# A change to a kernel

A Trainium2 kernel in raw Bass. Each change is traced through the code before it is run; then its result is given, and at the end why.

## The inputs

The reference program's inputs, by name, type and shape:

~~~text
x: float32 [32, 128, 128]
ctx_1024: float32 [32, 128, 128]
mask_1x1xSxS2_ik0: int32 [1, 1, 128, 128]
L0_attn_Wq: float32 [128, 128]
L0_attn_bq: float32 [128]
L0_attn_Wk: float32 [32, 128]
L0_attn_bk: float32 [32]
L0_attn_Wv: float32 [32, 128]
L0_attn_bv: float32 [32]
L0_attn_Wo: float32 [128, 128]
L0_attn_bo: float32 [128]
L0_xattn_w_q: float32 [128, 128]
L0_xattn_b_q: float32 [128]
L0_xattn_w_k: float32 [128, 128]
L0_xattn_b_k: float32 [128]
L0_xattn_w_v: float32 [128, 128]
L0_xattn_b_v: float32 [128]
L0_xattn_w_o: float32 [128, 128]
L0_xattn_b_o: float32 [128]
L0_ffn_sg_w: float32 [256, 128]
L0_ffn_su_w: float32 [256, 128]
L0_ffn_sd_w: float32 [128, 256]
L0_ffn_router_w: float32 [8, 128]
L0_ffn_routing_bias: float32 [8]
L0_ffn_wg: float32 [8, 256, 128]
L0_ffn_wu: float32 [8, 256, 128]
L0_ffn_wd: float32 [8, 128, 256]
L1_attn_Wq: float32 [1024, 128]
L1_attn_Wk: float32 [1024, 128]
L1_attn_Wv: float32 [1024, 128]
L1_attn_Wo: float32 [128, 1024]
L1_attn_rel_bias: float32 [32, 16]
L1_xattn_Wq: float32 [128, 128]
L1_xattn_bq: float32 [128]
L1_xattn_Wk: float32 [128, 128]
L1_xattn_bk: float32 [128]
L1_xattn_Wv: float32 [128, 128]
L1_xattn_bv: float32 [128]
L1_xattn_Wo: float32 [128, 128]
L1_xattn_bo: float32 [128]
L1_ffn_router_w: float32 [128, 8]
L1_ffn_w1: float32 [8, 128, 128]
L1_ffn_w2: float32 [8, 128, 128]
L1_ffn_shared_gate_up: float32 [128, 256]
L1_ffn_shared_down: float32 [128, 128]
L1_ffn_shared_gate_w: float32 [128, 1]
~~~

## The kernel

This version passes the check below. Parts that the changes do not touch are left out, as marked.

~~~python
from contextlib import ExitStack
import numpy as np
import concourse.bass as bass
from concourse import mybir
ALU = mybir.AluOpType
ACT = mybir.ActivationFunctionType
AX = mybir.AxisListType
F32 = mybir.dt.float32
F32R = mybir.dt.float32r
BF16 = mybir.dt.bfloat16
I32 = mybir.dt.int32
B, S, D = 32, 128, 128
H, HD = 16, 8
G = 2
NG = B // G
GT = G * S
RING = 4
UNITS = 4
HU = H // UNITS
PARTS = 3
WINDOWS = ((0, PARTS), (1, PARTS), (2, PARTS))
ROWS = sum(hi - lo for lo, hi in WINDOWS) * HD
HALVES = 2
HH = H // HALVES
BASE = 64
TILE = 32
SHIFT = 2
FA, SA, LA, MA, VA = 5, 4, 3, 3, 3
EPS = 1e-5
# ... lines 30 to 32 left out
        self.reg, self.k = reg, k
    def batch(self, mul, add=0):
        if self.reg is None:
            return self.k * mul + add
        return self.reg * (self.STEPS * mul) + (self.k * mul + add)
    def group(self, mul, add=0):
        if self.reg is None:
            return (self.k // G) * mul + add
        return self.reg * (self.STEPS // G * mul) + ((self.k // G) * mul + add)
    def turn(self, mul, add=0, ahead=0):
# ... lines 43 to 47 left out
    def has(self, lo, hi):
        return self.reg is not None or lo <= self.k <= hi
def need(engine, semaphore, value):
    if isinstance(value, int) and value <= 0:
        return
    engine.wait_ge(semaphore, value)
def apart(engine, t, turns):
    if t.reg is not None:
        engine.sem_inc(turns, 1)
class Semaphores:
    def __init__(self, nc):
        self.nc, self.made = nc, []
    def stage(self, name):
        def sem(label):
            self.made.append(self.nc.alloc_semaphore(f"{name}_{label}"))
            return self.made[-1]
# ... lines 64 to 79 left out
def steps(engine, emit, first, loop_from, loop_to, last):
    for k in range(first, loop_from):
        emit(At(None, k))
    with engine.Fori(0, (loop_to - loop_from) // At.STEPS) as i:
        for k in range(loop_from, loop_from + At.STEPS):
            emit(At(i, k))
    for k in range(loop_to, last + 1):
        emit(At(None, k))
class Prepare:
# ... lines 89 to 91 left out
        self.splits, self.folds, self.by_rel = splits, folds, by_rel
# ... lines 93 to 100 left out
    def load(self, nc, sp, step, of_steps, late, loaded, lo_made):
        pieces = self.pieces(late)
        if late and pieces and step == 0:
            sp.wait_ge(lo_made, 1)
        each = -(-len(pieces) // of_steps)
        for staging, source in pieces[step * each:(step + 1) * each]:
# ... lines 107 to 113 stand in the diff
        for h in range(KVH):
            sp.dma_start(bias[:, h % 2, h // 2, :], bass.AP(by_rel_dram, h * S * RELS + S - 1, [[RELS - 1, S], [1, S]])).then_inc(bias_loaded, 16)
        sp.wait_ge(bias_loaded, 16 * KVH)
    def on_act(self, nc, act, i, early_loaded, late_loaded, hi_made):
# ... lines 118 to 121 left out
        staging, _, hi, _ = self.splits[i]
        nc.scalar.copy(hi[:], staging[:]).then_inc(hi_made, 1)
    def on_pool(self, nc, pool, early_loaded, hi_made, lo_made, fold_step):
        def lo_of(i):
            staging, _, hi, lo = self.splits[i]
            pool.wait_ge(hi_made, i + 1)
            nc.gpsimd.tensor_tensor(lo[:], staging[:], hi[:].bitcast(F32), ALU.subtract).then_inc(lo_made, 1)
        early = range(min(self.LATE, len(self.splits)))
        for i in early:
            lo_of(i)
        count = 0
        if self.folds:
            pool.wait_ge(early_loaded, 16 * len(self.pieces(False)))
        for staging, _, halves, total, factor in self.folds:
            nc.gpsimd.tensor_tensor(halves[:], staging[:, 0:2], staging[:, 2:4], ALU.add).then_inc(fold_step, 1)
            pool.wait_ge(fold_step, count + 1)
            nc.gpsimd.tensor_tensor(halves[:, 0, :], halves[:, 0, :], halves[:, 1, :], ALU.add).then_inc(fold_step, 1)
            pool.wait_ge(fold_step, count + 2)
            nc.gpsimd.tensor_scalar(total[:], halves[:, 0, :], factor, 0.0, ALU.mult, ALU.add).then_inc(fold_step, 1)
            count += 3
            pool.wait_ge(fold_step, count)
# ... lines 143 to 175 stand in the diff
    with ExitStack() as ctx:
        def sb(label, shape, dt=F32):
            return ctx.enter_context(nc.sbuf_tensor(f"{name}_{label}", shape, dt))
        def psum(label, shape, dt=F32):
            return ctx.enter_context(nc.psum_tensor(f"{name}_{label}", shape, dt))
# ... lines 181 to 198 left out
        qk_dram = [nc.dram_tensor(f"{name}_qk_parts{p}", (2, PARTS, D, GT), BF16) for p in range(RING)]
# ... lines 200 to 215 left out
            drop_k = sb("drop_k", [S, S], BF16)
            qm = sb("qm", [D, GT])
# ... lines 218 to 226 stand in the diff
        by_rel_stored, bias_loaded = sem("by_rel_stored"), sem("bias_loaded")
        xn_ready = sem("xn_ready")
        xnT_made = sem("xnT_made")
        xnT_ready = sem("xnT_ready")
        kv_loaded = [sem(f"kv_loaded{p}") for p in range(RING)]
# ... lines 232 to 237 left out
        qk_placed = [sem(f"qk_placed{p}") for p in range(RING)]
# ... lines 239 to 256 left out
        x_done = sem("x_done")
        stats_taken = sem("stats_taken")
# ... lines 259 to 265 stand in the diff
            return (t.k // G + ahead) % RING
        def rows_of(half, n):
            return slice(half * BASE, half * BASE + n)
        def heads_of(u):
            half, first = u % HALVES, u // HALVES * HU
            return half, range(first, first + HU)
        @block.sync
        def _(sp):
# ... lines 274 to 282 left out
            def emit(t):
                if t.k % 2 == 0 and t.has(-2 * LA, 2 * NG - 2 - 2 * LA):
# ... lines 285 to 289 left out
                    row = 0
                    for lo, hi in WINDOWS:
                        n = (hi - lo) * HD
                        for half in range(HALVES):
                            source = bass.AP(qk_dram[p], half * HH * GT, [[H * GT, n], [(PARTS + lo) * D * GT, 2], [1, HH * GT]])
# ... lines 295 to 304 left out
                if kv_src is not None and t.k % 2 == 0 and t.has(-2 * FA, 2 * NG - 4 - 2 * FA):
# ... lines 306 to 310 left out
                    sp.dma_start(kvT[p][:], kv_src[:, bass.ds(t.group(GT, (FA + 1) * GT), GT)]).then_inc(kv_loaded[p], 16)
# ... lines 312 to 320 left out
                if t.reg is None and LOOP_TO + 4 <= t.k < LOOP_TO + 7:
                    prepare.load(nc, sp, t.k - LOOP_TO - 4, 3, True, prep_late, prep_lo)
                if prepare.by_rel is not None and t.reg is None and t.k == LOOP_TO:
                    prepare.spread_bias(sp, by_rel_stored)
                if prepare.by_rel is not None and t.k == LAST:
                    prepare.load_bias(sp, by_rel_stored, bias_loaded)
# ... lines 327 to 333 stand in the diff
                need(pool, qk_stored[slot(t, FA) % 2], t.pair(16, FA))
                apart(pool, t, turns_pool)
                for c in range(2):
                    pool.wait_ge(qk_ready, t.group(2, FA * 2 + c + 1))
                    apart(pool, t, turns_pool)
                    full = qk_full[:, c, :]
                    hi, mid, lo = (made[:, c, r if c == 0 else PARTS - 1 - r] for r in range(PARTS))
                    def did(ins):
# ... lines 342 to 344 left out
                        pool.wait_ge(split_step, t.group(SPLITS, FA * SPLITS + a))
# ... lines 346 to 354 left out
            def emit(t):
                even = t.k % 2 == 0
                if even and t.has(-2 * FA, 2 * NG - 2 - 2 * FA):
                    split(t)
                    if t.k == -2 * FA:
                        pool.wait_ge(loaded, 16 * LOADS)
# ... lines 361 to 373 stand in the diff
                dve.wait_ge(loaded, 16 * LOADS)
                nc.vector.tensor_scalar(keep[:], mask_in[:], 0.0, None, ALU.not_equal).then_inc(mask_step, 1)
# ... lines 376 to 380 left out
                nc.vector.tensor_scalar(keep[:], keep[:], -1.0, 1e30, ALU.add, ALU.mult).then_inc(mask_step, 1)
                dve.wait_ge(mask_step, 6)
                nc.vector.tensor_scalar(drop_q[:], keep[:, 0, :], row_any[:, 0:1], None, ALU.mult).then_inc(mask_step, 1)
# ... lines 384 to 390 stand in the diff
                last.then_inc(xn_ready, 1)
                if t.k == FIRST:
                    for p in range(RING):
                        nc.vector.memset(V[p][:], 1.0).then_inc(v_filled, 1)
            def maxima(t, u):
                if t.has(-MA, B - MA - 1):
# ... lines 397 to 399 left out
                    half, heads = heads_of(u)
                    nc.vector.tensor_reduce(neg_max[:, half, heads.start:heads.stop], ps_max[:, u % 2, :].rearrange("q (h k) -> q h k", h=HU),
                                            AX.X, ALU.max, negate=True).then_inc(max_taken, 1)
            def emit(t):
                odd = t.k % 2 == 1
                maxima(t, 0)
                maxima(t, 1)
                if t.has(2, B + 1):
# ... lines 408 to 410 left out
                    nc.vector.tensor_tensor(xb, ps_out[:, 1, :], xb, ALU.add).then_inc(x_done, 1)
                maxima(t, 2)
                if t.has(1, B):
# ... lines 414 to 417 left out
                    nc.vector.tensor_tensor(o_tok[:], o_spread[:, :, 0:HD], recip[:].unsqueeze(2).to_broadcast([S, H, HD]), ALU.mult).then_inc(o_ready, 1)
                maxima(t, 3)
                if t.has(-MA, B - MA - 1):
# ... lines 421 to 423 left out
                    dve.wait_ge(shift_hi, t.batch(1, MA + 1))
                    nc.vector.tensor_tensor(shift[:, :, 1, :], neg_max[:], shift[:, :, 0, :], ALU.subtract).then_inc(shift_ready, 1)
# ... lines 426 to 434 stand in the diff
            act.wait_ge(qk_loaded, 64)
            def exp_unit(t, u):
                act.wait_ge(exp_scored, t.batch(UNITS, u + 1))
                need(act, pv_done, t.batch(UNITS, -UNITS + u + 1))
                half, heads = heads_of(u ^ 1)
                nc.scalar.activation(E[:, half, heads.start:heads.stop, :], ps_exp[:, u % 2, :].rearrange("k (h q) -> k h q", h=HU), ACT.Exp,
                                     scale=scale).then_inc(exp_done, 1)
            def emit(t):
                now, nxt, prev = t.has(0, B - 1), t.has(1 - MA, B - MA), t.has(1, B)
# ... lines 444 to 488 left out
        def _(pe):
# ... lines 490 to 526 left out
            def values(t, u):
                p, j = (t.k - 1) // G % RING, (t.k - 1) % G
                half, heads = heads_of(u ^ 1)
# ... lines 530 to 583 left out
            def emit(t):
                even = t.k % 2 == 0
                now, nxt, prev = t.has(0, B - 1), t.has(1 - MA, B - MA), t.has(1, B)
                front = even and t.has(-2 * FA, 2 * NG - 2 - 2 * FA)
                for u in range(UNITS):
                    scores(t, u)
                    if prev and u < 2:
                        values(t, 2 * u)
                        values(t, 2 * u + 1)
                    if u == 0 and nxt:
                        turn_shift(t)
                    if u == 1 and t.has(2, B + 1):
                        output(t)
                    if u == 1 and front:
                        transpose_x(t)
                    if u == 2 and prev:
                        turn_spread(t)
                    if u == 2 and front:
                        project_qk(t)
                if not even and t.has(1 - 2 * VA, 2 * NG - 1 - 2 * VA):
                    project_v(t)
                if prev:
                    turn_o(t)
            steps(pe, emit, FIRST, LOOP_FROM, LOOP_TO, LAST)
KVH, WD = 4, 64
# ... lines 609 to 615 stand in the diff
            return ctx.enter_context(nc.sbuf_tensor(f"{name}_{label}", shape, dt))
        def psum(label, shape):
            return ctx.enter_context(nc.psum_tensor(f"{name}_{label}", shape, F32))
# ... lines 619 to 633 left out
        ps_pT = psum("ps_pT", [S, KVH, S])
        ps_o = psum("ps_o", [128, 4, S])
# ... lines 636 to 642 stand in the diff
        recip_ready, probs_ready = sem("recip_ready"), sem("probs_ready")
# ... lines 644 to 661 stand in the diff
                last.then_inc(xn_ready, 1)
            def emit(t):
                even = t.k % 2 == 0
                if t.has(-1, B - 2):
# ... lines 666 to 669 left out
                    nc.vector.tensor_tensor(probs[:], E[:], recip[:].unsqueeze(2).to_broadcast([S, KVH, S]), ALU.mult).then_inc(probs_ready, 1)
                if t.has(-2, B - 3):
                    dve.wait_ge(scored, t.batch(1, 3))
                    need(dve, exp_done, t.batch(1, 2))
                    nc.vector.tensor_tensor(scores[:], ps_scores[:, :, 0:2 * S].rearrange("q r (j k) -> q r j k", j=2), bias[:], ALU.add).then_inc(biased, 1)
# ... lines 675 to 682 left out
                if t.has(0, B - 1):
                    dve.wait_ge(y_made, t.batch(1, 1))
                    xb = row(x_sb, t.batch(1, 0))
                    nc.vector.tensor_tensor(xb, ps_xy[:, GT:GT + D], xb, ALU.add).then_inc(x_done, 1)
# ... lines 687 to 693 stand in the diff
            def emit(t):
                now = t.has(0, B - 1)
                front = t.k % 2 == 0 and t.has(-4, 2 * NG - 6)
# ... lines 697 to 723 left out
        def _(pe):
            def emit(t):
                even = t.k % 2 == 0
# ... lines 727 to 780 left out
MG = 4
NMG = B // MG
MT = MG * S
EXP = 8
SLOTS = 16
# ... lines 786 to 791 left out
    def uses(self, mul, add=0):
        k = self.k // 2 + add
        return mul * k if self.reg is None else self.reg * mul + mul * k
def pair_steps(engine, emit, first, loop_from, loop_to, last):
# ... lines 796 to 798 left out
        for k in range(loop_from, loop_from + 2):
            emit(Turn(i, k))
# ... lines 801 to 807 stand in the diff
    n_up = sum(up for _, up in chunks)
    UPS = 3 if n_up == C else 1
    GATES = 2 if n_up == C else 3
    HB = 3 if n_up == C else 6
    LAG = HB // 3 + 2
    with ExitStack() as ctx:
        def sb(label, shape, dt=F32, stack=ctx):
            return stack.enter_context(nc.sbuf_tensor(f"{name}_{label}", shape, dt))
# ... lines 816 to 824 left out
        with ExitStack() as front:
# ... lines 826 to 840 left out
            combine = fsb("combine", [S, B, SLOTS])
            combineT = fsb("combineT", [128, 4, S])
            ps_xT = front.enter_context(nc.psum_tensor(f"{name}_ps_xT", [D, 2, MT], F32))
# ... lines 844 to 850 stand in the diff
            cT_made, cT_ready, cT_stored = sem("cT_made"), sem("cT_ready"), sem("cT_stored")
            turns_pool = sem("turns_front")
            block = front.enter_context(nc.Block())
            FIRST, LAST, LOOP_FROM, LOOP_TO = -1, NMG, 1, NMG - 1
            @block.sync
            def _(sp):
# ... lines 857 to 859 left out
                sp.dma_start(cT_dram.rearrange("(q b) e t -> (b e) q t", q=4), combineT[:]).then_inc(cT_stored, 16)
                sp.wait_ge(cT_stored, 16)
# ... lines 862 to 868 stand in the diff
                        pool.wait_ge(xnT_ready, t.batch(1, 2))
                        apart(pool, t, turns_pool)
                        tokens = bass.ds(t.batch(MT), MT)
                        nc.gpsimd.tensor_tensor(xl[:, tokens], xnT[t.k % 2][:], xh[:, tokens].bitcast(F32), ALU.subtract).then_inc(xl_ready, 1)
# ... lines 873 to 883 stand in the diff
                        last.then_inc(xn_ready, 1)
                pair_steps(dve, emit, FIRST, LOOP_FROM, LOOP_TO, LAST)
                step = 0
                def did(ins, semaphore=route_step):
                    nonlocal step
                    step += semaphore is route_step
# ... lines 890 to 895 left out
                dve.wait_ge(logits_made, NMG + 1)
# ... lines 897 to 907 left out
                for choice in range(2):
                    source = (probs, others)[choice]
# ... lines 910 to 929 left out
                def emit(t):
                    if t.has(0, NMG - 1):
                        act.wait_ge(xT_made, t.batch(1, 1))
                        need(act, logits_made, t.batch(1, 0))
                        need(act, xl_ready, t.batch(1, 0))
                        nc.scalar.copy(xh[:, bass.ds(t.batch(MT), MT)], ps_xT[:, t.k % 2, :])
                        nc.scalar.copy(xnT[t.k % 2][:], ps_xT[:, t.k % 2, :]).then_inc(xnT_ready, 1)
# ... lines 937 to 946 left out
            def _(pe):
                pe.wait_ge(small_loaded, 48)
                pe.sem_inc(logits_made, 1)
                def emit(t):
                    if t.has(0, NMG - 1):
                        pe.wait_ge(xn_ready, t.batch(1, 1))
                        need(pe, xnT_ready, t.batch(1, 0))
                        for j in range(MG):
                            last = nc.tensor.transpose(ps_xT[:, t.k % 2, j * S:(j + 1) * S], xn[t.k % 2][:, j, :], ident[:])
                        last.then_inc(xT_made, 1)
                    if t.has(1, NMG):
                        pe.wait_ge(xnT_ready, t.batch(1, 1))
                        for j in range(MG):
                            last = nc.tensor.matmul(ps_logits[:, bass.ds(t.batch(MG, j - MG), 1), :].rearrange("s a e -> s (a e)"),
                                                    xnT[(t.k - 1) % 2][:, j * S:(j + 1) * S], router[:], start=True, stop=True)
                        last.then_inc(logits_made, 1)
                pair_steps(pe, emit, FIRST, LOOP_FROM, LOOP_TO, LAST)
                pe.wait_ge(combined, 1 if sigmoid_top2 else 2)
# ... lines 965 to 967 left out
        def psum(label, shape):
            return ctx.enter_context(nc.psum_tensor(f"{name}_{label}", shape, F32))
# ... lines 970 to 978 left out
        ps_tok = psum("ps_tok", [S, MG, D])
        turns_sp = sem("turns_sp")
        gate_made, up_made = sem("gate_made"), sem("up_made")
# ... lines 982 to 995 stand in the diff
            return sum(x <= c for x in of)
        def wait_lo(engine, t, c, group=0):
# ... lines 998 to 1003 left out
        def _(sp):
            def emit(t):
                if t.has(0, NMG - 2):
                    p = (t.k + 1) % 2
                    if both:
                        need(sp, weighted, t.batch(len(both)))
                        apart(sp, t, turns_sp)
                    need(sp, hidden_ready, t.batch(C))
                    apart(sp, t, turns_sp)
                    load_share(sp, p, t.batch(MG, MG))
# ... lines 1014 to 1023 stand in the diff
                            pool.wait_ge(share_loaded[t.k % 2], t.uses(16, 1))
                        pool.wait_ge(act_ready, t.batch(C, c + 1))
                        need(pool, hidden_ready, t.batch(C, c + 1 - 2))
                        nc.gpsimd.tensor_tensor(as_group(shared_out[c % 2][:]), as_group(act_out[b][:]), share[t.k % 2][:, :, row, :],
                                                ALU.mult).then_inc(weighted, 1)
                    if c in lo_by_pool:
                        pool.wait_ge(hi_ready, t.batch(C, c + 1))
                        need(pool, down_done, t.batch(C, c + 1 - HB))
                        nc.gpsimd.tensor_tensor(hidden_lo[b][:], hidden[b][:], hidden_hi[b][:].bitcast(F32), ALU.subtract).then_inc(lo_pool, 1)
            pair_steps(pool, emit, FIRST, LOOP_FROM, LOOP_TO, LAST)
        @block.vector
        def _(dve):
            dve.sem_inc(x_added, 1)
            def make_hidden(t, c):
                row, up = chunks[c]
# ... lines 1039 to 1041 left out
                else:
                    wait_lo(dve, t, c - HB + C, -1)
# ... lines 1044 to 1052 left out
                else:
                    if c == 0:
                        dve.wait_ge(share_loaded[t.k % 2], t.uses(16, 1))
                    dve.wait_ge(act_ready, t.batch(C, c + 1))
                    nc.vector.tensor_tensor(as_group(hidden[b][:]), as_group(act_out[b][:]), share[t.k % 2][:, :, row, :],
                                            ALU.mult).then_inc(hidden_ready, 1)
            def take_lo(t, c, group=0):
                if c in lo_by_dve:
                    b = buffer(t, c, group)
                    dve.wait_ge(hi_ready, t.batch(C, group * C + c + 1))
                    need(dve, down_done, t.batch(C, group * C + c + 1 - HB))
                    nc.vector.tensor_tensor(hidden_lo[b][:], hidden[b][:], hidden_hi[b][:].bitcast(F32), ALU.subtract).then_inc(lo_dve, 1)
            def emit(t):
                now, prev = t.has(0, NMG - 1), t.has(1, NMG)
                for c in range(C):
                    if now:
                        make_hidden(t, c)
                    if now and c > 0:
                        take_lo(t, c - 1)
                    if prev and c == 0:
                        take_lo(t, C - 1, -1)
                    if prev and c == ADD_C:
# ... lines 1075 to 1086 stand in the diff
            act.sem_inc(y_copied, 1)
            def squash(t, c):
                act.wait_ge(gate_made, t.batch(C, c + 1))
                need(act, hidden_ready, t.batch(C, c + 1 - HB))
                k = t.k * C + c
                nc.scalar.activation(act_out[k % HB][:], ps_gate[:, k % GATES, :], ACT.Silu).then_inc(act_ready, 1)
            def take_hi(t, c, group=0):
                b = buffer(t, c, group)
                act.wait_ge(hidden_ready, t.batch(C, group * C + c + 1))
                need(act, down_done, t.batch(C, group * C + c + 1 - HB))
                nc.scalar.copy(hidden_hi[b][:], hidden[b][:]).then_inc(hi_ready, 1)
            def emit(t):
                now, prev = t.has(0, NMG - 1), t.has(1, NMG)
                for c in range(C):
                    if now:
                        squash(t, c)
                    if now and c > 0:
                        take_hi(t, c - 1)
                    if prev and c == 0:
                        take_hi(t, C - 1, -1)
                    if prev and c == EVAC_C + LAG - 1:
                        act.wait_ge(down_done, t.batch(C, 0))
                        need(act, y_turned, t.batch(1, 0))
                        nc.scalar.copy(yT[:], ps_y[:, (t.k - 1) % 2, :]).then_inc(y_copied, 1)
            pair_steps(act, emit, FIRST, LOOP_FROM, LOOP_TO, LAST)
        @block.tensor
        def _(pe):
# ... lines 1114 to 1130 left out
            def last_product(t, c):
# ... lines 1132 to 1135 left out
                three(ps_y[:, t.k % 2, :], down_hi[:, c, :], down_lo[:, c, :], hidden_hi[b][:], hidden_lo[b][:], c == 0, c == C - 1).then_inc(down_done, 1)
            def emit(t):
                now, prev = t.has(0, NMG - 1), t.has(1, NMG)
                for c in range(C):
                    if c + LAG < C and now:
                        first_products(t, c + LAG, 0)
                    if c + LAG >= C and t.has(-1, NMG - 2):
                        first_products(t, c + LAG - C, 1)
                    if now:
                        last_product(t, c)
                    if prev and c == TURN_C:
                        pe.wait_ge(y_copied, t.batch(1, 1))
                        need(pe, x_added, t.batch(1, 0))
                        for j in range(MG):
                            last = nc.tensor.transpose(ps_tok[:, j, :], yT[:, j * S:(j + 1) * S], ident[:])
                        last.then_inc(y_turned, 1)
            pair_steps(pe, emit, FIRST, LOOP_FROM, LOOP_TO, LAST)
def load(nc, sem, a, x_sb, norm, ident, identb, QK, by_rel):
# ... lines 1154 to 1165 stand in the diff
        block = ctx.enter_context(nc.Block())
        @block.sync
        def _(sp):
            sp.dma_start(table[:], a["shared1_bias"]).then_inc(table_loaded, 16)
            sp.dma_start(buckets[:], a["shared1_buckets"]).then_inc(table_loaded, 16)
            for i in range(QUARTERS):
                part = slice(i * B // QUARTERS, (i + 1) * B // QUARTERS)
                sp.dma_start(x_sb[:, part, :], a["x"][part].rearrange("b s d -> s b d")).then_inc(x_loaded[i], 16)
        @block.gpsimd
        def _(pool):
            nc.gpsimd.memset(ident[:], 0.0).then_inc(ident_step, 1)
            pool.wait_ge(ident_step, 1)
            nc.gpsimd.affine_select(out=ident[:], in_=ident[:], compare_op=ALU.not_equal, fill=1.0, base=0,
                                    pattern=[[-1, D]], channel_multiplier=1).then_inc(ident_step, 1)
            pool.wait_ge(ident_step, 2)
            nc.gpsimd.tensor_copy(identb[:], ident[:]).then_inc(ident_step, 1)
# ... lines 1182 to 1191 stand in the diff
            dve.wait_ge(table_loaded, 32)
            nc.vector.tensor_tensor(table_halves[:], table[:, 0:2], table[:, 2:4], ALU.add).then_inc(fold_step, 1)
            dve.wait_ge(fold_step, 1)
            nc.vector.tensor_tensor(table_mean[:], table_halves[:, 0, :], table_halves[:, 1, :], ALU.add).then_inc(fold_step, 1)
            dve.wait_ge(fold_step, 2)
# ... lines 1197 to 1205 stand in the diff
            nc.scalar.copy(by_rel[:], ps_rel[:]).then_inc(rel_ready, 1)
        @block.tensor
        def _(pe):
            pe.wait_ge(fold_step, 3)
            nc.tensor.matmul(ps_rel[:], table_mean[:], buckets[:], start=True, stop=True).then_inc(rel_made, 1)
def store(nc, sem, out, x_sb):
    with nc.Block() as block:
        x_stored = sem("x_stored")
        @block.sync
        def _(sp):
            sp.dma_start(out.rearrange("b s d -> s b d"), x_sb[:]).then_inc(x_stored, 16)
            sp.wait_ge(x_stored, 16)
def decoder(nc, a, out):
    scale = HD ** -0.5
    with ExitStack() as ctx:
        def sb(stack, label, shape, dt=F32):
            return stack.enter_context(nc.sbuf_tensor(label, shape, dt))
        x_sb = sb(ctx, "x_sb", [S, B, D])
        norm = Norm(nc, ctx)
        ident, identb = sb(ctx, "ident", [D, D]), sb(ctx, "identb", [D, D], BF16)
        bias = sb(ctx, "bias", [S, 2, 2, S])
        QK = [sb(ctx, f"QK{p}", [D, 2, HH, GT], BF16) for p in range(RING)]
        def heads(sem, name, kv, mask, prepare):
            names = ("q", "k", "v", "o", "bq", "bk", "bv", "bo")
            head_attention(nc, sem, name, x_sb, norm, ident, identb, QK, {c: a[f"{name}_{c}"] for c in names}, kv, mask, scale, prepare)
# ... lines 1231 to 1236 left out
        def splits(staging, layer, made):
            whole = [sb(staging, f"experts{layer}_whole{i}", [128, len(CHUNKS[layer]), 128]) for i in range(Prepare.LATE)]
            return [(whole[i % Prepare.LATE][:, 0:n], a[f"experts{layer}_{kind}"], *made[2 * i:2 * i + 2])
                    for i, (kind, n) in enumerate(counts(layer).items())]
        def mixture(sem, layer, made):
            name = f"experts{layer}"
# ... lines 1243 to 1249 stand in the diff
        with ExitStack() as shared:
            folded = [sb(shared, f"shared1_{c}", [D, FEAT]) for c in "qkvo"]
# ... lines 1252 to 1261 left out
            shared_head_attention(nc, sems.stage("shared1"), "shared1", x_sb, norm, ident, folded, bias)
# ... lines 1263 to 1268 left out
        store(nc, sems.stage("store"), out, x_sb)
        sems.clear()
def head_weights(name, wq, bq, wk, bk, wv, bv, wo, bo):
# ... lines 1272 to 1276 left out
    return {
# ... lines 1278 to 1280 left out
        f"{name}_o": wo.T, f"{name}_bo": np.tile(bo[None], (S, 1)),
    }
def layout(i):
# ... lines 1284 to 1296 left out
        at = 0
# ... lines 1298 to 1312 left out
    a |= {
# ... lines 1314 to 1317 left out
        "experts1_router_bias": padded(np.zeros((S, 1), np.float32)), "experts1_rank": rank,
    }
    f = {k[8:]: v for k, v in i.items() if k.startswith("L1_attn_")}
# ... lines 1321 to 1332 stand in the diff
    import concourse.bacc as bacc
    from concourse.bass_utils import run_bass_kernel_spmd
    nc = bacc.Bacc("TRN2", target_bir_lowering=False, num_devices=1)
    arrays = {f"in_{k}": np.ascontiguousarray(v) for k, v in layout(inputs).items()}
# ... lines 1337 to 1340 left out
~~~

## The check

Each version is built for the chip and then run in the instruction-level simulator with its race detector on. The run must end, and the outputs must be finite and agree with the reference within bounds. A version can fail by a data race, a semaphore race, a deadlock, NaN or inf, wrong values, a read of memory that it has not written, or a refusal by the build. The simulator fills memory that was never written with NaN and refuses most reads of bytes that still belong to an earlier tile.

## Change 1, to the kernel above

~~~diff
--- before.py
+++ after.py
@@ -107,7 +107,8 @@
             sp.dma_start(staging, source).then_inc(loaded, 16)
     def spread_bias(self, sp, by_rel_stored):
         source, by_rel_dram, _ = self.by_rel
-        sp.dma_start(by_rel_dram.ap(), source[0:KVH, :].unsqueeze(1).to_broadcast([KVH, S, RELS])).then_inc(by_rel_stored, 16)
+        copies = KVH * S // D
+        sp.dma_start(by_rel_dram.ap().rearrange("h (p i) r -> (h p) i r", i=copies), source[:].unsqueeze(1).to_broadcast([D, copies, RELS])).then_inc(by_rel_stored, 16)
     def load_bias(self, sp, by_rel_stored, bias_loaded):
         _, by_rel_dram, bias = self.by_rel
         sp.wait_ge(by_rel_stored, 16)
@@ -143,33 +144,35 @@
         for i in range(len(early), len(self.splits)):
             lo_of(i)
 class Norm:
-    SHARES = (0, 4, 12, B)
+    SLOTS = 8
     def __init__(self, nc, ctx):
         def sb(label, shape):
             return ctx.enter_context(nc.sbuf_tensor(label, shape, F32))
-        self.stats = sb("norm_stats", [S, B, 6])
-        self.moments = sb("norm_moments", [S, B, 2])
-        self.var_eps = sb("norm_var_eps", [S, B])
-        self.minus_half = sb("norm_minus_half", [S, B])
+        self.stats = sb("norm_stats", [S, self.SLOTS, 6])
+        self.moments = sb("norm_moments", [S, self.SLOTS, 2])
+        self.var_eps = sb("norm_var_eps", [S, self.SLOTS])
+        self.eps = sb("norm_eps", [S, self.SLOTS])
+        self.minus_half = sb("norm_minus_half", [S, self.SLOTS])
+        self.one = sb("norm_one", [S, self.SLOTS])
+        self.mean = sb("norm_mean", [S, B])
         self.rstd = sb("norm_rstd", [S, B])
-    def variances(self, nc, dve, moments_ready, var_ready):
-        for b in range(B):
-            last = nc.vector.bn_aggr(self.moments[:, b, :], self.stats[:, b, :])
-        last.then_inc(moments_ready, 1)
-        dve.wait_ge(moments_ready, 1)
-        nc.vector.tensor_scalar(self.var_eps[:], self.moments[:, :, 1], EPS, None, ALU.add).then_inc(var_ready, 1)
-    def rstds(self, nc, pool, var_ready, rstd_ready):
-        pool.wait_ge(var_ready, 1)
-        for lo, hi in zip(self.SHARES, self.SHARES[1:]):
-            nc.gpsimd.tensor_tensor(self.rstd[:, lo:hi], self.var_eps[:, lo:hi], self.minus_half[:, lo:hi], ALU.pow).then_inc(rstd_ready, 1)
-    def wait(self, dve, rstd_ready, t, last_batch):
-        dve.wait_ge(rstd_ready, sum(last_batch >= lo for lo in self.SHARES[:-1]) if t.reg is None else len(self.SHARES) - 1)
+    def constants(self, nc):
+        nc.vector.memset(self.eps[:], EPS)
+        nc.vector.memset(self.minus_half[:], -0.5)
+        nc.vector.memset(self.one[:], 1.0)
+    def aggregate(self, nc, slot):
+        return nc.vector.bn_aggr(self.moments[:, slot, :], self.stats[:, slot, :])
+    def finish(self, nc, pool, slot, batch, n, var_ready, count, finished):
+        ring, these = slice(slot, slot + n), bass.ds(batch, n)
+        nc.gpsimd.tensor_tensor(self.var_eps[:, ring], self.moments[:, ring, 1], self.eps[:, ring], ALU.add).then_inc(var_ready, 1)
+        nc.gpsimd.tensor_tensor(self.mean[:, these], self.moments[:, ring, 0], self.one[:, ring], ALU.mult)
+        pool.wait_ge(var_ready, count)
+        nc.gpsimd.tensor_tensor(self.rstd[:, these], self.var_eps[:, ring], self.minus_half[:, ring], ALU.pow).then_inc(finished, 1)
     def normalise(self, nc, out, x_sb, batch):
         one = bass.ds(batch, 1)
-        return nc.vector.tensor_scalar(out, row(x_sb, batch), self.moments[:, one, 0], self.rstd[:, one], ALU.subtract, ALU.mult)
-    def take_stats(self, nc, x_sb, batch):
-        one = bass.ds(batch, 1)
-        return nc.vector.bn_stats(self.stats[:, one, :].rearrange("s a d -> s (a d)"), row(x_sb, batch))
+        return nc.vector.tensor_scalar(out, row(x_sb, batch), self.mean[:, one], self.rstd[:, one], ALU.subtract, ALU.mult)
+    def take_stats(self, nc, x_sb, slot, batch):
+        return nc.vector.bn_stats(self.stats[:, slot, :], row(x_sb, batch))
 def row(x_sb, batch):
     return x_sb[:, bass.ds(batch, 1), :].rearrange("s a d -> s (a d)")
 def head_attention(nc, sem, name, x_sb, norm, ident, identb, QK, w, kv_src, mask, scale, prepare):
@@ -218,9 +221,7 @@
         turns_sp, turns_pool, turns_dve = sem("turns_sp"), sem("turns_pool"), sem("turns_dve")
         loaded, qk_loaded = sem("loaded"), sem("qk_loaded")
         mask_step = sem("mask_step")
-        moments_ready = sem("moments_ready")
-        var_ready = sem("var_ready")
-        rstd_ready = sem("rstd_ready")
+        moments_ready, var_ready, rstd_ready = sem("moments_ready"), sem("var_ready"), sem("rstd_ready")
         v_filled = sem("v_filled")
         prep_early, prep_late = sem("prep_early"), sem("prep_late")
         prep_hi, prep_lo, prep_fold = sem("prep_hi"), sem("prep_lo"), sem("prep_fold")
@@ -259,7 +260,7 @@
         LOADS = 4 + 2 * masked
         N_SPLIT = 4 + masked
         SPLITS = N_SPLIT + 4
-        FIRST, LAST = -2 * FA - 1, B + 1
+        FIRST, LAST = -2 * FA - 1, B + 2
         LOOP_FROM, LOOP_TO = 4, 20
         block = ctx.enter_context(nc.Block())
         def slot(t, ahead=0):
@@ -327,7 +328,7 @@
             steps(sp, emit, FIRST, LOOP_FROM, LOOP_TO, LAST)
         @block.gpsimd
         def _(pool):
-            norm.rstds(nc, pool, var_ready, rstd_ready)
+            pool.sem_inc(rstd_ready, norm.SLOTS // G)
             def split(t):
                 a = 0
                 made = parts[slot(t, FA) % 2]
@@ -361,13 +362,17 @@
                     pool.wait_ge(xn_ready, t.group(1, FA + 1))
                     xg = x_sb[:, bass.ds(t.group(G, FA * G), G), :]
                     nc.gpsimd.tensor_tensor(xg, xg, bo[:].unsqueeze(1).to_broadcast([S, G, D]), ALU.add).then_inc(x_biased, 1)
+                if t.k == 2 * NG - 2 * FA and t.reg is None:
+                    prepare.on_pool(nc, pool, prep_early, prep_hi, prep_lo, prep_fold)
+                if even and t.has(4, B + 2):
+                    pool.wait_ge(moments_ready, t.group(1, -1))
+                    apart(pool, t, turns_pool)
+                    norm.finish(nc, pool, (t.k - 4) % norm.SLOTS, t.group(G, -2 * G), G, var_ready, t.group(1, -1), rstd_ready)
             if masked:
                 pool.wait_ge(mask_step, 8)
             steps(pool, emit, FIRST, LOOP_FROM, LOOP_TO, LAST)
-            prepare.on_pool(nc, pool, prep_early, prep_hi, prep_lo, prep_fold)
         @block.vector
         def _(dve):
-            norm.variances(nc, dve, moments_ready, var_ready)
             if masked:
                 nc.vector.memset(ones[:], 1.0).then_inc(mask_step, 1)
             if masked:
@@ -384,7 +389,6 @@
                 nc.vector.tensor_tensor(drop_k[:], keep[:, 1, :], any_all[:], ALU.mult).then_inc(mask_step, 1)
                 dve.wait_ge(mask_step, 8)
             def normalise(t):
-                norm.wait(dve, rstd_ready, t, t.k + 2 * FA + 2)
                 need(dve, xnT_made, t.group(1, FA + 1))
                 for j in range(G):
                     last = norm.normalise(nc, xn[:, j, :], x_sb, t.group(G, (FA + 1) * G + j))
@@ -426,9 +430,17 @@
                 if t.has(2, B + 1):
                     dve.wait_ge(x_done, t.batch(1, -1))
                     apart(dve, t, turns_dve)
-                    norm.take_stats(nc, x_sb, t.batch(1, -2)).then_inc(stats_taken, 1)
+                    norm.take_stats(nc, x_sb, (t.k - 2) % norm.SLOTS, t.batch(1, -2)).then_inc(stats_taken, 1)
                 if odd and t.has(-2 * FA - 1, 2 * NG - 2 * FA - 3):
                     normalise(t)
+                if odd and t.has(3, B + 1):
+                    dve.wait_ge(stats_taken, t.batch(1, -1))
+                    apart(dve, t, turns_dve)
+                    dve.wait_ge(rstd_ready, t.group(1, 0))
+                    apart(dve, t, turns_dve)
+                    for j in range(G):
+                        last = norm.aggregate(nc, (t.k - 3 + j) % norm.SLOTS)
+                    last.then_inc(moments_ready, 1)
             steps(dve, emit, FIRST, LOOP_FROM, LOOP_TO, LAST)
         @block.scalar
         def _(act):
@@ -609,7 +621,7 @@
 FEAT = KVH * WD
 REP = H // KVH
 RELS = 2 * S
-HEAD_PAD = 32
+BUCKETS = 32
 def shared_head_attention(nc, sem, name, x_sb, norm, ident, folded, bias):
     with ExitStack() as ctx:
         def sb(label, shape, dt=F32):
@@ -636,7 +648,7 @@
         ps_xy = psum("ps_xy", [D, 512])
         ps_q, ps_k = psum("ps_q", [128, 2, GT]), psum("ps_k", [128, 2, GT])
         ps_v = psum("ps_v", [S, G, FEAT])
-        moments_ready, var_ready, rstd_ready = sem("moments_ready"), sem("var_ready"), sem("rstd_ready")
+        moments_ready, var_ready, rstd_ready, turns_pool = sem("moments_ready"), sem("var_ready"), sem("rstd_ready"), sem("turns_pool")
         xn_ready, xT_made, xT_ready = sem("xn_ready"), sem("xT_made"), sem("xT_ready")
         qk_made, qk_ready, v_made, v_ready = sem("qk_made"), sem("qk_ready"), sem("v_made"), sem("v_ready")
         scored, biased, max_ready, exp_done = sem("scored"), sem("biased"), sem("max_ready"), sem("exp_done")
@@ -644,18 +656,22 @@
         pT_made, pT_ready = sem("pT_made"), sem("pT_ready")
         pv_done, o_ready, y_made, x_done = sem("pv_done"), sem("o_ready"), sem("y_made"), sem("x_done")
         stats_taken, turns_dve = sem("stats_taken"), sem("turns_dve")
-        FIRST, LAST, LOOP_FROM, LOOP_TO = -5, B, 4, 20
+        FIRST, LAST, LOOP_FROM, LOOP_TO = -5, B + 1, 4, 20
         block = ctx.enter_context(nc.Block())
         def par(t, off=0):
             return ((t.k + off) // G) % RING
         @block.gpsimd
         def _(pool):
-            norm.rstds(nc, pool, var_ready, rstd_ready)
+            pool.sem_inc(rstd_ready, norm.SLOTS // G)
+            def emit(t):
+                if t.k % 2 == 1 and t.has(3, B + 1):
+                    pool.wait_ge(moments_ready, t.group(1, 0))
+                    apart(pool, t, turns_pool)
+                    norm.finish(nc, pool, (t.k - 3) % norm.SLOTS, t.group(G, -G), G, var_ready, t.group(1, 0), rstd_ready)
+            steps(pool, emit, FIRST, LOOP_FROM, LOOP_TO, LAST)
         @block.vector
         def _(dve):
-            norm.variances(nc, dve, moments_ready, var_ready)
             def normalise(t):
-                norm.wait(dve, rstd_ready, t, t.k + 6)
                 need(dve, xT_made, t.group(1, 3))
                 for j in range(G):
                     last = norm.normalise(nc, xn[:, j, :], x_sb, t.group(G, 3 * G + j))
@@ -687,7 +703,15 @@
                 if t.has(1, B):
                     dve.wait_ge(x_done, t.batch(1, 0))
                     apart(dve, t, turns_dve)
-                    norm.take_stats(nc, x_sb, t.batch(1, -1)).then_inc(stats_taken, 1)
+                    norm.take_stats(nc, x_sb, (t.k - 1) % norm.SLOTS, t.batch(1, -1)).then_inc(stats_taken, 1)
+                if even and t.has(2, B):
+                    dve.wait_ge(stats_taken, t.batch(1, 0))
+                    apart(dve, t, turns_dve)
+                    dve.wait_ge(rstd_ready, t.group(1, 0))
+                    apart(dve, t, turns_dve)
+                    for j in range(G):
+                        last = norm.aggregate(nc, (t.k - 2 + j) % norm.SLOTS)
+                    last.then_inc(moments_ready, 1)
             steps(dve, emit, FIRST, LOOP_FROM, LOOP_TO, LAST)
         @block.scalar
         def _(act):
@@ -801,7 +825,7 @@
     for k in range(loop_to, last + 1):
         emit(Turn(None, k))
 def experts(nc, sem, name, x_sb, norm, ident, w, matrices, layer):
-    sigmoid_top2 = layer == 0
+    sigmoid_top2, is_last = layer == 0, layer == 1
     chunks = CHUNKS[layer]
     rows = EXP + layer
     C = len(chunks)
@@ -844,7 +868,6 @@
             ps_logits = front.enter_context(nc.psum_tensor(f"{name}_ps_logits", [S, B, SLOTS], F32))
             ps_cT = front.enter_context(nc.psum_tensor(f"{name}_ps_cT", [128, 4, S], F32))
             small_loaded, preset = sem("small_loaded"), sem("preset")
-            moments_ready, var_ready, rstd_ready = sem("moments_ready"), sem("var_ready"), sem("rstd_ready")
             xn_ready, xT_made, xnT_ready = sem("xn_ready"), sem("xT_made"), sem("xnT_ready")
             xl_ready, logits_made = sem("xl_ready"), sem("logits_made")
             route_step, squashed, combined = sem("route_step"), sem("squashed"), sem("combined")
@@ -862,7 +885,6 @@
                 load_share(sp, 0, 0)
             @block.gpsimd
             def _(pool):
-                norm.rstds(nc, pool, var_ready, rstd_ready)
                 pool.sem_inc(xl_ready, 1)
                 def emit(t):
                     if t.has(0, NMG - 1):
@@ -873,11 +895,9 @@
                 pair_steps(pool, emit, FIRST, LOOP_FROM, LOOP_TO, LAST)
             @block.vector
             def _(dve):
-                norm.variances(nc, dve, moments_ready, var_ready)
                 nc.vector.memset(combine[:], 0.0).then_inc(preset, 1)
                 def emit(t):
                     if t.has(-1, NMG - 2):
-                        norm.wait(dve, rstd_ready, t, MG * t.k + 2 * MG - 1)
                         need(dve, xT_made, t.batch(1, 0))
                         for j in range(MG):
                             last = norm.normalise(nc, xn[(t.k + 1) % 2][:, j, :], x_sb, t.batch(MG, MG + j))
@@ -982,14 +1002,18 @@
         act_ready, weighted, hidden_ready = sem("act_ready"), sem("weighted"), sem("hidden_ready")
         hi_ready, lo_dve, lo_pool = sem("hi_ready"), sem("lo_dve"), sem("lo_pool")
         down_done, y_copied, y_turned, x_added = sem("down_done"), sem("y_copied"), sem("y_turned"), sem("x_added")
-        stats_taken, turns_dve = sem("stats_taken"), sem("turns_dve")
+        stats_taken, moments_ready = sem("stats_taken"), sem("moments_ready")
+        var_ready, rstd_ready = sem("var_ready"), sem("rstd_ready")
+        turns_dve, turns_pool = sem("turns_dve"), sem("turns_pool")
+        ADD_C = 6
+        NORM_C = ADD_C + 3
         block = ctx.enter_context(nc.Block())
         FIRST, LAST, LOOP_FROM, LOOP_TO = -1, NMG, 1, NMG - 1
         both = [c for c in range(C) if chunks[c][0] is not None and chunks[c][1]]
         up_at = {c: i for i, c in enumerate(c for c in range(C) if chunks[c][1])}
         lo_by_pool = [c for c in range(C) if not sigmoid_top2 and c % 2 == 0 and c < EXP]
         lo_by_dve = [c for c in range(C) if c not in lo_by_pool]
-        EVAC_C, TURN_C, ADD_C = 1, 3, 6
+        EVAC_C, TURN_C = 1, 3
         def buffer(t, c, group=0):
             return ((t.k + group) * C + c) % HB
         def before(of, c):
@@ -1014,10 +1038,15 @@
             pair_steps(sp, emit, FIRST, LOOP_FROM, LOOP_TO, LAST)
         @block.gpsimd
         def _(pool):
+            pool.sem_inc(rstd_ready, 2)
             def emit(t):
-                if not t.has(0, NMG - 1):
-                    return
                 for c, (row, up) in enumerate(chunks):
+                    if not is_last and c == min(NORM_C, C - 1) and t.has(1, NMG):
+                        pool.wait_ge(moments_ready, t.batch(1, 0))
+                        apart(pool, t, turns_pool)
+                        norm.finish(nc, pool, (t.k - 1) % 2 * MG, t.batch(MG, -MG), MG, var_ready, t.batch(1, 0), rstd_ready)
+                    if not t.has(0, NMG - 1):
+                        continue
                     b = buffer(t, c)
                     if c in both:
                         if c == both[0]:
@@ -1075,12 +1104,20 @@
                         dve.wait_ge(y_turned, t.batch(1, 1))
                         nc.vector.tensor_tensor(x_sb[:, bass.ds(t.batch(MG, -MG), MG), :], ps_tok[:], x_sb[:, bass.ds(t.batch(MG, -MG), MG), :],
                                                 ALU.add).then_inc(x_added, 1)
-                    if prev and c == ADD_C + 1:
+                    if not is_last and prev and c == ADD_C + 1:
                         dve.wait_ge(x_added, t.batch(1, 1))
                         apart(dve, t, turns_dve)
                         for j in range(MG):
-                            last = norm.take_stats(nc, x_sb, t.batch(MG, j - MG))
+                            last = norm.take_stats(nc, x_sb, (t.k - 1) % 2 * MG + j, t.batch(MG, j - MG))
                         last.then_inc(stats_taken, 1)
+                    if not is_last and prev and c == ADD_C + 2:
+                        dve.wait_ge(stats_taken, t.batch(1, 0))
+                        apart(dve, t, turns_dve)
+                        dve.wait_ge(rstd_ready, t.batch(1, 0))
+                        apart(dve, t, turns_dve)
+                        for j in range(MG):
+                            last = norm.aggregate(nc, (t.k - 1) % 2 * MG + j)
+                        last.then_inc(moments_ready, 1)
             pair_steps(dve, emit, FIRST, LOOP_FROM, LOOP_TO, LAST)
         @block.scalar
         def _(act):
@@ -1154,12 +1191,12 @@
     with ExitStack() as ctx:
         def sb(label, shape):
             return ctx.enter_context(nc.sbuf_tensor(f"load_{label}", shape, F32))
-        table = sb("table", [D, REP, HEAD_PAD])
-        table_halves = sb("table_halves", [D, 2, HEAD_PAD])
-        table_mean = sb("table_mean", [D, HEAD_PAD])
-        buckets = sb("buckets", [D, RELS])
-        ps_rel = ctx.enter_context(nc.psum_tensor("ps_rel", [HEAD_PAD, RELS], F32))
-        ident_step, filled, stats_taken = sem("ident_step"), sem("filled"), sem("stats_taken")
+        table = sb("table", [BUCKETS, REP, D])
+        table_halves = sb("table_halves", [BUCKETS, 2, D])
+        table_mean = sb("table_mean", [BUCKETS, D])
+        buckets = sb("buckets", [BUCKETS, RELS])
+        ps_rel = ctx.enter_context(nc.psum_tensor("ps_rel", [D, RELS], F32))
+        ident_step, filled, stats_taken, pool_filled, moments_ready, var_ready, rstd_ready = sem("ident_step"), sem("filled"), sem("stats_taken"), sem("pool_filled"), sem("moments_ready"), sem("var_ready"), sem("rstd_ready")
         table_loaded, fold_step, rel_made, rel_ready = sem("table_loaded"), sem("fold_step"), sem("rel_made"), sem("rel_ready")
         QUARTERS = 4
         x_loaded = [sem(f"x_loaded{i}") for i in range(QUARTERS)]
@@ -1182,10 +1219,14 @@
             pool.wait_ge(ident_step, 3)
             for half in range(HALVES):
                 for p in range(RING // 2):
-                    nc.gpsimd.memset(QK[p][half * BASE + 32:half * BASE + 64, 1], 1.0).then_inc(filled, 1)
+                    nc.gpsimd.memset(QK[p][half * BASE + 32:half * BASE + 64, 1], 1.0).then_inc(pool_filled, 1)
+            pool.wait_ge(pool_filled, RING)
+            for i in range(QUARTERS):
+                pool.wait_ge(moments_ready, i + 1)
+                norm.finish(nc, pool, 0, i * B // QUARTERS, B // QUARTERS, var_ready, i + 1, rstd_ready)
         @block.vector
         def _(dve):
-            nc.vector.memset(norm.minus_half[:], -0.5)
+            norm.constants(nc)
             for half in range(HALVES):
                 for p in range(RING // 2, RING):
                     nc.vector.memset(QK[p][half * BASE + 32:half * BASE + 64, 1], 1.0).then_inc(filled, 1)
@@ -1197,9 +1238,15 @@
             nc.vector.tensor_scalar(table_mean[:], table_mean[:], 1.0 / REP, None, ALU.mult).then_inc(fold_step, 1)
             for i in range(QUARTERS):
                 dve.wait_ge(x_loaded[i], 16)
+                need(dve, moments_ready, i)
                 for b in range(i * B // QUARTERS, (i + 1) * B // QUARTERS):
-                    last = norm.take_stats(nc, x_sb, b)
-            last.then_inc(stats_taken, 1)
+                    last = norm.take_stats(nc, x_sb, b % norm.SLOTS, b)
+                last.then_inc(stats_taken, 1)
+                dve.wait_ge(stats_taken, i + 1)
+                need(dve, rstd_ready, i)
+                for b in range(i * B // QUARTERS, (i + 1) * B // QUARTERS):
+                    last = norm.aggregate(nc, b % norm.SLOTS)
+                last.then_inc(moments_ready, 1)
         @block.scalar
         def _(act):
             act.wait_ge(rel_made, 1)
@@ -1243,7 +1290,7 @@
             experts(nc, sem, name, x_sb, norm, ident, {c: a[f"{name}_{c}"] for c in ("router", "router_bias", "rank")}, made, layer)
         sems = Semaphores(nc)
         with ExitStack() as relative:
-            by_rel = sb(relative, "by_rel", [HEAD_PAD, RELS])
+            by_rel = sb(relative, "by_rel", [D, RELS])
             by_rel_dram = nc.dram_tensor("by_rel_dram", (KVH, S, RELS), F32)
             load(nc, sems.stage("load"), a, x_sb, norm, ident, identb, QK, by_rel)
             heads(sems.stage("self0"), "self0", None, None, Prepare(by_rel=(by_rel, by_rel_dram, bias)))
@@ -1321,12 +1368,11 @@
     for c in "qkv":
         a[f"shared1_{c}"] = f[f"W{c}"].T.reshape(D, REP, FEAT)
     a["shared1_o"] = f["Wo"].T.reshape(REP, 2, 128, D).transpose(2, 0, 1, 3).reshape(128, REP, FEAT)
-    table = np.zeros((D, REP, HEAD_PAD), np.float32)
-    table[:f["rel_bias"].shape[0], :, :KVH] = f["rel_bias"].reshape(-1, REP, KVH)
+    table = np.repeat(f["rel_bias"].reshape(BUCKETS, REP, KVH), D // KVH, axis=2)
     rel = np.arange(RELS) - (S - 1)
     bucket = (np.abs(rel)[:, None] >= np.array(BOUNDS)).sum(1) + 16 * (rel > 0)
     a["shared1_bias"] = table
-    a["shared1_buckets"] = (np.arange(D)[:, None] == bucket[None]).astype(np.float32)
+    a["shared1_buckets"] = (np.arange(BUCKETS)[:, None] == bucket[None]).astype(np.float32)
     return a
 BOUNDS = (1, 2, 3, 4, 5, 6, 7, 8, 12, 16, 23, 32, 46, 64, 91)
 def kernel(**inputs):
~~~

### Trace

1. Hunks in order.
 - `spread_bias` writes `by_rel_dram` from a 128-partition source.
 - `Norm` now has 8-slot rings for `stats`, `moments`, `var_eps`, `eps`, `minus_half` and `one`, and `[S, B]` arrays `mean` and `rstd`. `finish` runs on Pool.
 - `head_attention`: LAST becomes 34, `rstd_ready` is preset to 4, `on_pool` moves into step 22, and aggregation and finish become per group.
 - `shared_head_attention`: the same scheme, with LAST 33.
 - `experts`: the front norm is removed. The main block gets ring norms unless `is_last`, and `ADD_C`/`NORM_C` are added.
 - `load`: the bias table becomes `[32, 4, 128]`, `by_rel` gets 128 rows, and Pool finishes four quarters.
 - Host: `np.repeat` of the table, and 32 bucket rows.

2. Bias path. `table_mean` is `[32,128]` and `buckets` is `[32,256]`, so the matmul gives `[128,256]`. That matches `ps_rel` at 1024 bytes per partition, inside one 2 KiB bank. The host repeats each of 4 heads 32 times, so output row p holds head p//32.

3. Is the DRAM rearrange regular? `copies` = 4·128/128 = 4. The destination `(h p) i r` has h stride 32768 and p stride 4·256 = 1024. Since 32·1024 = 32768, they merge to 128 rows. Source row h·32+p goes to head h, rows 4p to 4p+3, so all 128 rows per head are written. `load_bias` still waits on `by_rel_stored`.

4. Load stage, DVE. `norm.constants` writes eps, -0.5 and 1 before any aggregate. Pool reads them only after `pool.wait_ge(moments_ready, i + 1)`, carried by a later DVE instruction. VectorE's queue is strict FIFO, and each listed statistics instruction follows the memsets and several waits. QK on Pool: 2 halves × 2 rings = 4 increments, and `wait_ge(pool_filled, RING)` is 4. The printed `load` lines contain no wait on the reduced `filled`.

5. Load ring reuse. Quarter i holds 8 batches in slots 0..7. Stats of quarter 1 wait `moments_ready` 1, so the aggregate reads of quarter 0 are over. Aggregates of quarter 1 wait `rstd_ready` 1, so Pool's `moments` reads are over. Pool's second write of `var_eps` waits `moments_ready` 2, which follows `rstd_ready` 1. At i = 3 the counts are 3, 4, 3, 4. Nothing is circular.

6. Does `rstd_ready` cover the unsignalled `mean` write? It precedes `pow` on Pool. The Trainium skill's GPSIMD engine page warns that consecutive Pool instructions do not synchronise the cores. Here every operand stays on its own partitions, and each core handles its share in turn; `pow` completes only when all eight are done. `mean` and `var_eps` are different memory, and `pow` waits `var_ready` for its input. The cross-core hazard does not arise.

7. New operands. `moments[:, ring, 1]` is `[S,n]` with step 2, `eps[:, ring]` is `[S,n]`, and `rstd[:, ds]` is `[S,n]`. All are SBUF fp32, so Pool touches no PSUM. Persistent norm storage falls from 1408 to 640 bytes per partition. The load tables grow by under 3 KiB.

8. `head_attention`, first trips. At k=2 stats go to slot 0, count 1. At k=3 stats go to slot 1, count 2. The aggregate waits `stats_taken` ≥ 2 and `rstd_ready` ≥ 1 (preset 4), on slots 0 and 1. Pool at k=4 waits `moments_ready` ≥ 1, takes slot 0, batches 0 and 1, `var_ready` count 1. At k=11 group 4 reuses slots 0 and 1: the wait is 5 = preset 4 + first finish. At k=33 the wait is 16, met by 12 finishes. Those run through Pool step 26, so nothing circular arises. Pool at k=34 finishes batches 30 and 31 with count 16.

9. Loop addressing. `slot` takes `(t.k // G + ahead) % RING` without the register, so a body must span a multiple of 8 steps. Ring slot `(t.k-2)%8` repeats with the same period. Groups use `reg * (STEPS // G * mul)` and agree. k=3 is in the prologue, and the loop covers 4..19.

10. Stats slot reuse in this block. Batch 8 writes slot 0 at k=10, and its former reader, the aggregate at k=3, is earlier on the same VectorE. Later VectorE results have also passed through several PE round trips (`o_ready`, `x_done`) before the k=10 wait. This write-after-read is ordered.

11. Removed waits: `norm.wait` before `normalise`. Who writes `mean` and `rstd` for it? The previous stage's Pool finishes do, and each stage has its own `nc.Block()`, which ends before the next stage. Does this stage's finish overwrite a value too early? Batch 0 is normalised at k=-11 and rewritten at k=4 through a chain starting from its own `x_done`.

12. Moved `on_pool`. It fires at k=22, outside the loop. Late SP loads run at 24..26 after `lo_made` ≥ 1, which Pool supplies. Pool may then wait for late `hi_made` before doing finish 22. Finishes 4..20 give 9+4 = 13, so DVE passes k=27 (wait 13) and stops at k=29 (wait 14). ACT can proceed to about step 30. If ACT makes the late hi copies by then, all drains. If they come later, a cycle forms. The call to `on_act` is left out and decides this. Front splits on Pool ended at k=20, so no other visible Pool output is held.

13. `shared_head_attention`. At k=1 stats count 1, and at k=2 count 2. The aggregate waits 2 and rstd 1. Pool at k=3 waits 1, slot 0, batch 2·1-2 = 0. Group 4 at k=10 waits 5. The last aggregate is at k=32 and the last finish at k=33, batches 30 and 31. LAST = 33 admits it.

14. `experts` layer 0. At k=1 stats go to slots 0..3, count 1. The aggregate waits 1 and rstd 1 (preset 2). Pool waits 1, slot 0, batches 0..3. At k=3 rstd ≥ 3 needs the first finish, so reuse is guarded. At k=8 the batches are 28..31 with count 8. The old `return` is now `continue` after the norm block, so k=8 reaches it.

15. Can Pool's wait block DVE there? DVE aggregates at c=8 after `make_hidden(t, 8)`, which may need Pool's weighted product for chunk 8. With C ≥ 10 Pool waits at c=9, after supplying it. With C=9 Pool waits at c=8 before supplying it, a cycle only if chunk 8 is in `both`. C=8 would leave `moments_ready` at 0. `CHUNKS` is left out. The case `chunks[c][0] is not None` shows chunks without an expert row besides the eight experts, which favours C ≥ 9, but the order is unseen.

16. Layer 1: stats, aggregate and finish all carry `not is_last`. Its front reads what the previous stage finished. The extra preset is harmless.

17. Weighing. The printed ring counts close, the bias layout is exact, and storage shrinks. The riskiest new access is DVE's overwrite of `moments` four groups later, closed by `dve.wait_ge(rstd_ready, t.group(1, 0))` against the preset of 4. The remaining doubt is a deadlock from steps 12 or 15, both resting on unseen lines. The forecast is a pass.

Verdict before the run: it passes the check (chance of passing: 73 in 100).

### Result

The version passed the check. It also gave the right result on a Trainium2 chip.

## Why change 1 passed

A near version failed with a data race:

~~~text
RaceCondition: Serialization hazard (Pool instruction with Q7 core 0 writing SBUF partitions 32-47 then Pool instruction with Q7 core 2 writing SBUF partitions 32-47): the earlier instruction is Pool instruction #10 and engine Pool is only synchronized with Pool instructions through #8 when the current instruction issues; two Q7 cores both reading, or both writing, the same 16 SBUF partitions at the same time can corrupt data and hang the Pool engine (seen on trn2 hardware). Make the Pool engine wait for the earlier instruction's completion before it issues the current one.
Earlier instruction:
[cut]
~~~

From that version to this one:

~~~diff
--- before.py
+++ after.py
@@ -1197,5 +1197,5 @@
         buckets = sb("buckets", [BUCKETS, RELS])
         ps_rel = ctx.enter_context(nc.psum_tensor("ps_rel", [D, RELS], F32))
-        ident_step, filled, stats_taken, moments_ready, var_ready, rstd_ready = sem("ident_step"), sem("filled"), sem("stats_taken"), sem("moments_ready"), sem("var_ready"), sem("rstd_ready")
+        ident_step, filled, stats_taken, pool_filled, moments_ready, var_ready, rstd_ready = sem("ident_step"), sem("filled"), sem("stats_taken"), sem("pool_filled"), sem("moments_ready"), sem("var_ready"), sem("rstd_ready")
         table_loaded, fold_step, rel_made, rel_ready = sem("table_loaded"), sem("fold_step"), sem("rel_made"), sem("rel_ready")
         QUARTERS = 4
@@ -1220,5 +1220,6 @@
             for half in range(HALVES):
                 for p in range(RING // 2):
-                    nc.gpsimd.memset(QK[p][half * BASE + 32:half * BASE + 64, 1], 1.0).then_inc(filled, 1)
+                    nc.gpsimd.memset(QK[p][half * BASE + 32:half * BASE + 64, 1], 1.0).then_inc(pool_filled, 1)
+            pool.wait_ge(pool_filled, RING)
             for i in range(QUARTERS):
                 pool.wait_ge(moments_ready, i + 1)
~~~

The easiest place to break is on Pool in `load`. The memsets write `QK[p][half * BASE + 32:half * BASE + 64, 1]`, starting at partition 32 or 96. `norm.finish` then works from partition 0 on the same engine. The message shows Q7 core 0 writing partitions 32-47, then core 2 writing them: cores are counted from the operand's start, so the same partitions change owner.

`pool.wait_ge(pool_filled, RING)` keeps this right. Two halves times `RING // 2` = 2 buffers give four increments, and `RING` is 4, so every memset has completed before the first finish.

In the near version the memsets incremented `filled`, and Pool had no such wait. `pool.wait_ge(moments_ready, i + 1)` waits for DVE's statistics, which say nothing about Pool's memsets. The likely pair is a half-0 memset and a `tensor_tensor` of the first `finish`; the message names neither. The separate semaphore also keeps DVE's memset increments, which go to `filled`, out of Pool's count.

The rule comes from the message, which states that the overlap can corrupt data and hang Pool on trn2. In the earlier passing kernel no `finish` followed these memsets in `load`; its Pool norm work stood in the next stage's block, likely ordered by the block's end. This version also ran correctly on the chip.

The trace in hindsight. The forecast was right, but the deciding hazard was not recognised. Step 4 counted the line that closes it: four increments, and "`wait_ge(pool_filled, RING)` is 4". It never said why the wait is needed.

One detail of step 1 is wrong: `ADD_C` is not added, since the old line `EVAC_C, TURN_C, ADD_C = 1, 3, 6` already set it to 6; it only moves, and `NORM_C` alone is new. Nothing in the forecast rests on that. Step 6's "The cross-core hazard does not arise" holds among the instructions of `finish`, which all start at partition 0; it left out the memsets starting at 32 and 96. Step 17 named the overwrite of `moments` as riskiest and missed this pair.

Steps 12 and 15 left deadlock doubts resting on the omitted `on_act` call and `CHUNKS`; the pass settles that neither deadlock occurs. Step 12's "about step 30" and step 15's leaning to `C ≥ 9` were guesses. Step 9 also rested on the omitted `At.STEPS`.

To carry over. When Pool work is added after Pool instructions whose operands start at another partition, check which Q7 core owns each shared group of 16 partitions, and find between them a Pool wait that covers the earlier instructions' completion, an explicit drain or a block's end; a wait on another engine's progress covers them only if that progress depends on them.
